# DLRM forward pass: embedding lookups, pairwise dot interactions, top MLP

A Trainium2 kernel in raw Bass, and a series of changes to it. Each change is traced through the code, then its result is given.

The batch of 2048 samples runs as 16 tiles of four 32-sample blocks. Rows of the large tables are gathered by indirect DMA into `X`, transposed by the tensor engine through `xt_ps` or by DMA through `planes` and `turned`, and moved by the scalar engine into `XT`, a ring of 17 blocks. The ten smallest tables, in group 0 the six smallest, are looked up group by group: the vector engine, helped by the scalar engine in the first two groups, builds one-hot rows from `ids_wide`, the tensor engine multiplies them with the tables into the bank that `hot_bank` names, and the scalar engine's `place_hot` copies the result into `XT`. The tensor engine then forms each sample's Gram matrix, the vector engine transposes and folds it, and three layers follow. Counting semaphores such as `hot_placed`, `gram_full`, `xt_moved` and `h1_moved` order the engines.

## The inputs

The reference program's inputs, by name, type and shape:

~~~text
r_bottom_output: float32 [2048, 128]
ids: int32 [2048, 26]
tbl_0: float32 [1250, 128]
tbl_1: float32 [12500, 128]
tbl_2: float32 [1250, 128]
tbl_3: float32 [12500, 128]
tbl_4: float32 [125000, 128]
tbl_5: float32 [1250, 128]
tbl_6: float32 [1000, 128]
tbl_7: float32 [1250, 128]
tbl_8: float32 [12500, 128]
tbl_9: float32 [1250, 128]
tbl_10: float32 [12500, 128]
tbl_11: float32 [12500, 128]
tbl_12: float32 [1250, 128]
tbl_13: float32 [12500, 128]
tbl_14: float32 [1000, 128]
tbl_15: float32 [12500, 128]
tbl_16: float32 [12500, 128]
tbl_17: float32 [1000, 128]
tbl_18: float32 [1250, 128]
tbl_19: float32 [1250, 128]
tbl_20: float32 [1000, 128]
tbl_21: float32 [1000, 128]
tbl_22: float32 [1250, 128]
tbl_23: float32 [1250, 128]
tbl_24: float32 [1250, 128]
tbl_25: float32 [1250, 128]
W_top1: float32 [479, 512]
b_top1: float32 [512]
W_top2: float32 [512, 256]
b_top2: float32 [256]
W_top3: float32 [256, 1]
~~~

## The kernel

This version passes the check below. Parts that the changes do not touch are left out, as marked.

~~~python
import concourse.bass as bass
import numpy as np
from concourse import mybir
from contextlib import ExitStack
P = 128
BATCH = 2048
TILES = BATCH // P
D = 128
TABLES = 26
SLOTS = TABLES + 1
PAD = 32
NG = SLOTS - 1
HALF = SLOTS // 2
PAIRS = SLOTS * (SLOTS - 1) // 2
N1, N2 = 512, 256
C1 = N1 // P
PARTS = 2
ALWAYS = 16
SOMETIMES = 4
HOT = TABLES - ALWAYS
HOT_BASE = HOT - SOMETIMES
FOUR = 4
BLOCKS = P // PAD
TILE_COLUMNS = BLOCKS * (1 + ALWAYS // FOUR)
BOTTOM_SLOT = ALWAYS + SOMETIMES
ROWS = 128
RING = 4
TURNED = 2
AHEAD = 2
SHARING = 2
KEPT = 17
STAGES = 5
ONEHOTS = 6
BOTTOMS = 6
PIECE_MAX = 4
BITE = 2
RUNS = 2
SPLIT_STEPS = 6
GROUPS_PER_BANK = 16
CHUNKS = [min(P, PAIRS - P * c) for c in range(-(-PAIRS // P))]
TAKEN = [8, 9, 9, 10, 9, 10, 9]
GROUPS = len(TAKEN)
STARTS = [sum(TAKEN[:n]) for n in range(GROUPS + 1)]
GROUP_OF = [n for n in range(GROUPS) for _ in range(TAKEN[n])]
WIDE = PAD * max(TAKEN)
LAST = BLOCKS * (TILES - 2)
HOTS = [HOT_BASE] + [HOT] * (GROUPS - 1)
THIRD = 3
LATE = HOTS.index(HOT)
FIRST = [sum(HOTS[:n]) for n in range(GROUPS + 1)]
LOOKUPS = [(n, u) for n in range(GROUPS) for u in range(HOTS[n])]
UNITS = []
for _t in range(TILES):
    if HOTS[GROUP_OF[BLOCKS * _t]] == HOT_BASE:
        UNITS.append((_t, None))
    UNITS += [(_t, _j) for _j in range(BLOCKS)]
UNITS_OF = {b: [n for n, (t, j) in enumerate(UNITS) if BLOCKS * t + (j or 0) == b] for b in range(TILES * BLOCKS)}
TURN_FROM, TURN_TO = 16, LAST + 1
BY_DMA = [n for b in range(TURN_FROM, TURN_TO) for n in UNITS_OF[b]]
DIRECT = [n for n in range(len(UNITS)) if n not in BY_DMA]
NTH = {n: k for order in (DIRECT, BY_DMA) for k, n in enumerate(order)}
JOBS = [(2 * m, 2 * m + 1) for m in range(TILES // 2 - 1)] + [(TILES - 2,), (TILES - 1,)]
JOB_OF = {t: (g, tiles.index(t)) for g, tiles in enumerate(JOBS) for t in tiles}
def fold_rows(k):
    ends = [0] + [-(-(HALF + P * (c + 1)) // NG) for c in range(len(CHUNKS) - 1)] + [HALF + 1]
    return ends[k], ends[k + 1]
def hot_slot(u):
    return BOTTOM_SLOT + 1 + u if u < HOT_BASE else ALWAYS + u - HOT_BASE
def pieces(chunks, most):
    return list(range(0, chunks, most)) + [chunks]
def kept(begin, end):
    out = []
    while begin < end:
        stop = min(end, (begin // KEPT + 1) * KEPT)
        out.append((begin, stop, slice(begin % KEPT, begin % KEPT + stop - begin)))
        begin = stop
    return out
def pick(rows):
    order = sorted(range(TABLES), key=lambda f: (rows[f], f))
    return order[:HOT], sorted(order[HOT:])
def features(hot, gathered):
    return [1 + f for f in gathered + hot[HOT_BASE:]] + [0] + [1 + f for f in hot[:HOT_BASE]]
def pair_row(a, b):
    f, g = min(a, b), max(a, b)
    return f * SLOTS - f * (f + 1) // 2 + g - f - 1
def folded_pairs():
    out = []
    for e in range(HALF, HALF + PAIRS):
        r, c = e // NG, e % NG
        if c >= HALF - r:
            out.append((HALF - r, c + 1))
        else:
            out.append((HALF + r, HALF + 1 + r + c))
    return out
def build(nc, table, rows_in, hot_ids, hot_tables, bottom_t, w1, b1, w2, row_vecs, out):
    fp32, fp32r, i16, i32 = mybir.dt.float32, mybir.dt.float32r, mybir.dt.int16, mybir.dt.int32
    ALU = mybir.AluOpType
    ACT = mybir.ActivationFunctionType
    HC = [t.shape[1] // D for t in hot_tables]
    HC_MAX = max(HC)
    PIECE = [pieces(c, PIECE_MAX) for c in HC]
    BITES = [pieces(c, BITE) for c in HC]
    FIRST_PIECE = [sum(len(p) - 1 for p in PIECE[:u]) for u in range(HOT + 1)]
    PIECE_OF = [(u, h) for u in range(HOT) for h in range(len(PIECE[u]) - 1)]
    ASKED = [(i, u, h) for i, (n, u) in enumerate(LOOKUPS) for h in range(len(BITES[u]) - 1)]
    FIRST_ASKED = [sum(1 for i, u, h in ASKED if LOOKUPS[i][0] < n) for n in range(GROUPS)]
    ASKED_AT = {(i, h): p for p, (i, u, h) in enumerate(ASKED)}
    LATE_PIECES = list(range(FIRST_PIECE[HOT_BASE], FIRST_PIECE[HOT]))
    PER_STEP = -(-len(LATE_PIECES) // SPLIT_STEPS)
    PRODUCTS = [[PARTS * sum(HC[:u]) for u in range(h + 1)] for h in HOTS]
    with ExitStack() as ctx:
        def sb(name, shape, dt=fp32):
            return ctx.enter_context(nc.sbuf_tensor(name, shape, dt))
        def ps(name, shape, dt=fp32):
            return ctx.enter_context(nc.psum_tensor(name, shape, dt))
        def sem(name):
            return ctx.enter_context(nc.semaphore(name))
        ident = sb("ident", [P, P])
        rows_sb = sb("rows_sb", [P, (TILES + 1) * TILE_COLUMNS], i32)
        idx = rows_sb[:, TILE_COLUMNS:(TILES + 1) * TILE_COLUMNS]
        X = sb("X", [P, RING, BLOCKS, D])
        planes = sb("planes", [P, TURNED, BLOCKS, 2, D], i16)
        turned = sb("turned", [P, TURNED, 2 * BLOCKS, P], i16)
        XT = sb("XT", [P, KEPT, PAD, SLOTS])
        ids_wide = sb("ids_wide", [ROWS, HOT, WIDE], i16)
        row_number = sb("row_number", [P, HC_MAX], i16)
        row_value = sb("row_value", [P, HC_MAX])
        minus_number = sb("minus_number", [P, HC_MAX], i16)
        minus_value = sb("minus_value", [P, HC_MAX])
        stage_sb = sb("stage_sb", [ROWS, STAGES * PIECE_MAX * D])
        stage = [stage_sb[:, PIECE_MAX * D * s:PIECE_MAX * D * (s + 1)] for s in range(STAGES)]
        tab = [sb(f"tab{u}", [ROWS, PARTS, HC[u] * D], fp32r) for u in range(HOT)]
        onehot = [sb(f"onehot{s}", [ROWS, BITE, WIDE], fp32r) for s in range(ONEHOTS)]
        bottomT = sb("bottomT", [P, BOTTOMS, P])
        Z = sb("Z", [P, NG, PAD])
# ... lines 136 to 143 left out
        ZT = [stage_sb[:, zt_at[s]:zt_at[s + 1]].rearrange("p (c t s) -> p c t s", t=2, s=P) for s in range(2)]
# ... lines 145 to 207 left out
        def wait(eng, s, value):
            if value > 0:
                eng.wait_ge(s, value)
        def hot_bank(i):
            if i < FIRST[THIRD]:
                return hot_ps[i % 2]
            return (hot_ps[0], hot_ps[1], xt_ps)[(i - FIRST[THIRD]) % 3]
        def width(n):
            return PAD * TAKEN[n]
        def last_bank(c):
            return (zt_ps, gram_ps[:, 0, :], gram_ps[:, 1, :])[c]
        def h1_bank(g, c):
            if g < len(JOBS) - 1:
                return h1_ps[:, 2 * P * (c % 2):2 * P * (c % 2) + P * len(JOBS[g])]
            return (h1_ps, hot_ps[0], hot_ps[1], xt_ps)[c][:, 0:P]
        def slice_of(b, begin=0, end=RUNS):
            n = GROUP_OF[b] + 1
            if n == GROUPS:
                return n, 0, 0
            at = RUNS * (b - STARTS[n - 1])
            slices = RUNS * TAKEN[n - 1]
            return n, PRODUCTS[n][-1] * (at + begin) // slices, PRODUCTS[n][-1] * (at + end) // slices
        def ended(b):
            n, low, high = slice_of(b)
            return [FIRST[n] + u for u in range(HOTS[n % GROUPS]) if low < PRODUCTS[n % GROUPS][u + 1] <= high]
        def placed_in(b):
            early = STARTS[GROUP_OF[b] + 2] - KEPT if GROUP_OF[b] + 2 <= GROUPS else 0
            if b < early:
                return []
            if b == early:
                return [i for k in range(STARTS[GROUP_OF[b]], b + 1) for i in ended(k)]
            return ended(b)
        def pieces_ended(b):
            n, low, high = slice_of(b)
            return [ASKED_AT[FIRST[n] + u, h] for u in range(HOTS[n % GROUPS]) for h in range(len(BITES[u]) - 1)
                    if low < PRODUCTS[n % GROUPS][u] + PARTS * BITES[u][h + 1] <= high]
        def is_shared(p):
            i, u, h = ASKED[p]
            return LOOKUPS[i][0] < SHARING and h == 1 and i > 0
        def shared_until(p):
            return sum(1 for k in range(p) if is_shared(k))
        def is_last(p):
            i, u, h = ASKED[p]
            return h == len(BITES[u]) - 2
        def asked_of(q):
            u, k = PIECE_OF[q]
            return [ASKED_AT[u, h] for h in range(len(BITES[u]) - 1) if PIECE[u][k] <= BITES[u][h] < PIECE[u][k + 1]]
        def wait_bottom(eng, t):
            eng.wait_ge(bottom_in[t // 2 % 3], 16 * (t // BOTTOMS + 1))
        @block.sync
        def _(sp):
            LOW = HOT // 2
            def turn(n):
                k = NTH[n]
                if k == 0:
                    sp.wait_ge(onehot_shared, shared_until(len(ASKED)))
                sp.wait_ge(planes_ready, k + 1)
                if k >= TURNED:
                    sp.wait_ge(xt_moved, BY_DMA[k - TURNED] + 1)
                sp.dma_start_transpose(turned[:, k % TURNED, :, :], planes[:, k % TURNED, :, :, :].rearrange("p k h d -> p (k h d)")
                                       ).then_inc(turned_in[k % TURNED], 16)
            def load_low_ids(n):
                sp.wait_ge(onehot_ready, ASKED_AT[FIRST[n - 1] + LOW, 0])
                if n <= SHARING:
                    sp.wait_ge(onehot_shared, shared_until(ASKED_AT[FIRST[n - 1] + LOW, 0]))
                sp.dma_start(ids_wide[:, 0:LOW, 0:width(n)],
                             hot_ids[n:n + 1, 0:LOW, 0:width(n)].to_broadcast([ROWS, LOW, width(n)])
                             ).then_inc(ids_low_in, 16)
            def load_high_ids(n):
                wait(sp, onehot_ready, ASKED_AT[FIRST[n], 0])
                if 0 < n <= SHARING:
                    sp.wait_ge(onehot_shared, shared_until(ASKED_AT[FIRST[n], 0]))
                sp.dma_start(ids_wide[:, LOW:HOTS[n], 0:width(n)],
                             hot_ids[n:n + 1, LOW:HOTS[n], 0:width(n)].to_broadcast([ROWS, HOTS[n] - LOW, width(n)])
                             ).then_inc(ids_high_in, 16)
            def load_piece(q):
                u, h = PIECE_OF[q]
                begin, end = PIECE[u][h], PIECE[u][h + 1]
                wait(sp, part1, q - STAGES + 1)
                sp.dma_start(stage[q % STAGES][:, 0:D * (end - begin)], hot_tables[u][:, D * begin:D * end]
                             ).then_inc(stage_in[q % STAGES], 16)
            def load_late(b):
                for q in LATE_PIECES[PER_STEP * b:PER_STEP * (b + 1)]:
                    load_piece(q)
            def turn_units(b):
                for n in UNITS_OF[b]:
                    if n in BY_DMA:
                        turn(n)
            def load_bottom(k):
                slot = k % (BOTTOMS // 2)
                if k >= BOTTOMS // 2:
                    sp.wait_ge(h1_full, C1 * (k - BOTTOMS // 2 + 1))
                    sp.wait_ge(bottom_placed, 2 * (k - BOTTOMS // 2 + 1))
                sp.dma_start(bottomT[:, 2 * slot:2 * slot + 2, :], bottom_t[:, 2 * k:2 * k + 2, :]
                             ).then_inc(bottom_in[slot], 16)
# ... lines 303 to 337 left out
        def _(pool):
# ... lines 339 to 352 left out
            for n, (t, j) in enumerate(UNITS):
# ... lines 354 to 360 left out
                for k in range(FOUR):
                    column = TILE_COLUMNS * t + (k if j is None else BLOCKS + FOUR * j + k)
                    pool.indirect_dma_start(X[:, n % RING, k, :], None, table,
                                            bass.IndirectOffsetOnAxis(idx[:, column:column + 1], 0)
                                            ).then_inc(gathered[n % RING], 16)
        @block.tensor
        def _(pe):
            def transposes(units):
                for n in units:
                    if n in DIRECT:
                        pe.wait_ge(gathered[n % RING], 16 * FOUR * (n // RING + 1))
                        if NTH[n] > 0:
                            pe.wait_ge(xt_moved, DIRECT[NTH[n] - 1] + 1)
                        for k in range(FOUR):
                            mm = pe.transpose(xt_ps[:, P * k:P * (k + 1)], X[:, n % RING, k, :], ident[:])
                        mm.then_inc(xt_full, 1)
            def gram(b, begin=0, end=RUNS):
                t, j = b // BLOCKS, b % BLOCKS
                if begin == 0:
                    pe.wait_ge(xt_moved, UNITS_OF[b][-1] + 1)
                    if b in STARTS:
                        pe.wait_ge(hot_placed, FIRST[GROUP_OF[b] + 1])
                    if j == 0:
                        pe.wait_ge(bottom_placed, t + 1)
                        wait(pe, z_ready, t)
                for pos in range(PAD * j + PAD * begin // RUNS, PAD * j + PAD * end // RUNS):
                    group, q = pos // 4, pos % 4
                    at = NG * (group % GROUPS_PER_BANK)
                    sample = XT[:, b % KEPT, pos % PAD, :]
                    mm = pe.matmul(gram_ps[PAD * q:PAD * q + SLOTS, group // GROUPS_PER_BANK, at:at + NG],
                                   sample, sample[:, 1:SLOTS], start=True, stop=True)
                if end == RUNS:
                    mm.then_inc(gram_full, 1)
            def lookups(n, begin, end):
                for at in range(begin, end):
                    u = sum(1 for p in PRODUCTS[n][1:] if p <= at)
                    i = FIRST[n] + u
                    c, part = (at - PRODUCTS[n][u]) // PARTS, (at - PRODUCTS[n][u]) % PARTS
                    if at == PRODUCTS[n][u]:
                        wait(pe, hot_placed, i - (1 if i < FIRST[3] + 2 else 2))
                    h = sum(1 for begin in BITES[u][1:] if begin <= c)
                    p = ASKED_AT[i, h]
                    if part == 0 and c == BITES[u][h]:
                        if n <= LATE and c in PIECE[u]:
                            pe.wait_ge(part0, FIRST_PIECE[u] + PIECE[u].index(c) + 1)
                            pe.wait_ge(part1, FIRST_PIECE[u] + PIECE[u].index(c) + 1)
                        pe.wait_ge(onehot_ready, p + 1)
                        if is_shared(p):
                            pe.wait_ge(onehot_shared, shared_until(p + 1))
                    mm = pe.matmul(hot_bank(i)[:, 0:width(n)], tab[u][:, part, D * c:D * (c + 1)],
                                   onehot[p % ONEHOTS][:, c - BITES[u][h], 0:width(n)],
                                   start=(c == 0 and part == 0), stop=(c == HC[u] - 1 and part == PARTS - 1))
                    if at + 1 == PRODUCTS[n][u + 1]:
                        mm.then_inc(hot_full, 1)
                    elif part == PARTS - 1 and c + 1 == BITES[u][h + 1]:
                        mm.then_inc(piece_used, 1)
            def z_transposes(t):
                pe.wait_ge(folded_all, t + 1)
                wait(pe, zt_moved, t)
                pairs = folded[:].rearrange("p r c -> p (r c)")[:, HALF:HALF + PAIRS]
                for c, k in enumerate(CHUNKS):
                    mm = pe.transpose(zt_ps[0:k, P * c:P * (c + 1)], pairs[:, P * c:P * c + k], ident[:])
                mm.then_inc(zt_full, 1)
            def layer1(g, c):
                tiles = JOBS[g]
# ... lines 426 to 434 left out
                pe.matmul(h1_bank(g, c), w1_sb[:, len(CHUNKS), P * c:P * (c + 1)],
                          bottomT[:, bottom:bottom + count, :], start=True, stop=False)
                for j, k in enumerate(CHUNKS):
                    mm = pe.matmul(h1_bank(g, c), w1_sb[0:k, j, P * c:P * (c + 1)],
                                   ZT[g % 2][0:k, j, 0:count, :], start=False, stop=(j == len(CHUNKS) - 1))
                mm.then_inc(h1_full, 1)
            def bottoms_last(begin, end):
                g = len(JOBS) - 1
                wait_bottom(pe, TILES - 1)
                pe.wait_ge(h1_moved, C1 * g)
                pe.wait_ge(hot_placed, len(LOOKUPS))
                if end == C1:
                    pe.wait_ge(xt_moved, len(UNITS))
                for c in range(begin, end):
                    pe.matmul(h1_bank(g, c), w1_sb[:, len(CHUNKS), P * c:P * (c + 1)],
                              bottomT[:, (TILES - 1) % BOTTOMS, :], start=True, stop=False)
            def z_transpose_last(c):
                k = CHUNKS[c]
                pe.wait_ge(last_folded, c + 1)
                if c == 0:
                    pe.wait_ge(zt_moved, TILES - 1)
                pairs = folded[:].rearrange("p r c -> p (r c)")[:, HALF:HALF + PAIRS]
                pe.transpose(last_bank(c)[0:k, 0:P], pairs[:, P * c:P * c + k], ident[:]).then_inc(last_turned, 1)
            def layer1_last(c, j):
                g = len(JOBS) - 1
                k = CHUNKS[j]
                if c == 0:
                    pe.wait_ge(last_moved, j + 1)
                mm = pe.matmul(h1_bank(g, c), w1_sb[0:k, j, P * c:P * (c + 1)], ZT[g % 2][0:k, j, 0, :],
                               start=False, stop=(j == len(CHUNKS) - 1))
                if j == len(CHUNKS) - 1:
                    mm.then_inc(h1_full, 1)
            def layer2(t, begin=0, end=C1):
                g = JOB_OF[t][0]
                if t == 0:
                    pe.wait_ge(w2_in, 16)
                if begin == 0:
                    wait(pe, h2_moved, t)
                for c in range(begin, end):
                    pe.wait_ge(h1_moved, C1 * g + c + 1)
                    mm = pe.matmul(h2_ps[:, 0:N2], h1T[:, c, P * (t % 2):P * (t % 2 + 1)], w2_sb[:, c, :],
                                   start=(c == 0), stop=(c == C1 - 1))
                if end == C1:
                    mm.then_inc(h2_full, 1)
            def mlp(t, j):
                g = t // 2 - 1
                if j == 1 and t > 0:
                    z_transposes(t - 1)
                if g >= 0:
                    if t % 2 == 0 and j >= 2:
                        layer1(g, j - 2)
                    if t % 2 == 1 and j < 2:
                        layer1(g, j + 2)
                    if t % 2 == 1 and j >= 2:
                        layer2(2 * g + j - 2)
            def step(b):
                t, j = b // BLOCKS, b % BLOCKS
                if t >= 2 and (t % 2 == 1 or j > 0):
                    lookups(*slice_of(b))
                    gram(b, 0, 1)
                    mlp(t, j)
                    gram(b, 1, RUNS)
                    transposes(UNITS_OF[b + 1])
                else:
                    for run in range(RUNS):
                        lookups(*slice_of(b, run, run + 1))
                        gram(b, run, run + 1)
                    transposes(UNITS_OF[b + 1][:-1])
                    mlp(t, j)
                    transposes(UNITS_OF[b + 1][-1:])
            def last_blocks():
                b, t = LAST - 1, TILES - 3
                lookups(*slice_of(b))
                pe.wait_ge(hot_placed, 1 + max(i for i in range(len(LOOKUPS)) if hot_bank(i) is xt_ps))
                transposes(UNITS_OF[b + 2])
                gram(b)
                mlp(t, BLOCKS - 1)
                b, t = LAST, TILES - 2
                gram(b)
                z_transposes(t - 1)
                gram(b + 1)
                transposes(UNITS_OF[b + 2])
                layer1(len(JOBS) - 3, 0)
                layer1(len(JOBS) - 3, 1)
                gram(b + 2)
                transposes(UNITS_OF[b + 3])
                layer1(len(JOBS) - 3, 2)
                layer1(len(JOBS) - 3, 3)
                layer2(t - 2)
                gram(b + 3)
                b, t = LAST + BLOCKS, TILES - 1
                transposes(UNITS_OF[b])
                layer2(t - 2)
                z_transposes(t - 1)
                gram(b)
                transposes(UNITS_OF[b + 1])
                layer1(len(JOBS) - 2, 0)
                layer1(len(JOBS) - 2, 1)
                gram(b + 1)
                transposes(UNITS_OF[b + 2])
                layer1(len(JOBS) - 2, 2)
                layer1(len(JOBS) - 2, 3)
                gram(b + 2)
                transposes(UNITS_OF[b + 3])
                bottoms_last(0, C1 - 1)
                gram(b + 3)
                layer2(t - 1, 0, C1 - 1)
                z_transpose_last(0)
                layer2(t - 1, C1 - 1, C1)
                z_transpose_last(1)
                bottoms_last(C1 - 1, C1)
                for c in range(C1):
                    layer1_last(c, 0)
                z_transpose_last(2)
                for c in range(C1):
                    for j in range(1, len(CHUNKS)):
                        layer1_last(c, j)
                layer2(t)
            pe.wait_ge(ident_ready, 1)
            pe.wait_ge(pads_zero, 1)
            pe.wait_ge(zt_pads_zero, 1)
            for u in range(HOT_BASE):
                lookups(0, PRODUCTS[0][u], PRODUCTS[0][u + 1])
                if u == 2:
                    transposes(UNITS_OF[0][:1])
                if u == 4:
                    transposes(UNITS_OF[0][1:])
            for b in range(LAST - 1):
                step(b)
            last_blocks()
        def move_direct(eng, copy, n):
            t, j = UNITS[n]
            eng.wait_ge(xt_full, NTH[n] + 1)
            if j is None:
                copy(XT[:, BLOCKS * t:BLOCKS * (t + 1), :, ALWAYS:ALWAYS + SOMETIMES],
                     xt_ps[:].rearrange("d (k s f) -> d k s f", s=PAD, f=FOUR)).then_inc(xt_moved, 1)
            else:
                b = BLOCKS * t + j
                wait(eng, gram_full, b - KEPT + 1)
                copy(XT[:, b % KEPT, :, 0:ALWAYS].rearrange("d s (k f) -> d s k f", f=FOUR),
                     xt_ps[:].rearrange("d (k s f) -> d s k f", s=PAD, f=FOUR)).then_inc(xt_moved, 1)
        def move_turned(eng, copy, n):
            t, j = UNITS[n]
            slot = NTH[n] % TURNED
            words = XT[:].bitcast(i16).rearrange("d b s (f h) -> d b s f h", h=2)
            eng.wait_ge(turned_in[slot], 16 * (NTH[n] // TURNED + 1))
            b = BLOCKS * t + j
            wait(eng, gram_full, b - KEPT + 1)
            for h in range(2):
                moved = copy(words[:, b % KEPT, :, 0:ALWAYS, h].rearrange("d s (k f) -> d s k f", f=FOUR),
                             turned[:, slot, h::2, :].rearrange("d k (s f) -> d s k f", f=FOUR))
            moved.then_inc(xt_moved, 1)
        @block.vector
        def _(dve):
            def one_hot(p):
                if p >= len(ASKED):
                    return
                i, u, h = ASKED[p]
                n = LOOKUPS[i][0]
                if p == 0:
                    dve.wait_ge(ids_first_in, 16)
                if h == 0 and u == (1 if n == 0 else 0):
                    dve.wait_ge(ids_low_in, 16 * (n + 1))
                if u == HOT // 2 and h == 0:
                    dve.wait_ge(ids_high_in, 16 * (n + 1))
                before = p - ONEHOTS
                if before >= 0 and is_last(before):
                    dve.wait_ge(hot_full, ASKED[before][0] + 1)
                elif before >= 0:
                    dve.wait_ge(piece_used, sum(1 for k in range(before + 1) if not is_last(k)))
                for c in range(BITES[u][h], BITES[u][h + 1] - (1 if is_shared(p) else 0)):
                    compared = dve.tensor_scalar(onehot[p % ONEHOTS][:, c - BITES[u][h], 0:width(n)],
                                                 ids_wide[:, u, 0:width(n)], row_value[:, c:c + 1], None, ALU.is_equal)
                compared.then_inc(onehot_ready, 1)
            def z_transpose(t):
                dve.wait_ge(gram_full, BLOCKS * (t + 1))
                wait(dve, folded_all, t)
                dve.transpose(Z[:].rearrange("p g (b m) -> p g b m", b=2),
                              gram_ps[:, :, 0:NG * GROUPS_PER_BANK].rearrange("p b (m g) -> p g b m", g=NG)
                              ).then_inc(z_ready, 1)
            def fold(t):
                dve.wait_ge(z_ready, t + 1)
                wait(dve, zt_full, t)
                dve.tensor_copy(folded[:], Z[:, :, HALF::-1].rearrange("p g f -> p f g")).then_inc(folded_high, 1)
                dve.wait_ge(folded_high, t + 1)
                first = PAD * (HALF - 1) + HALF + 1 + PAD + 1
                low = Z[:].rearrange("p g f -> p (g f)")[:, first:first + (PAD + 1) * (HALF - 1)]
                dve.copy_predicated(folded[:, 1:HALF, 0:HALF - 1], fill_mask[:].bitcast(i32),
                                    low.rearrange("p (r c) -> p r c", c=PAD + 1)[:, :, 0:HALF - 1]
                                    ).then_inc(folded_all, 1)
            def fold_last(k):
# ... lines 626 to 631 left out
                dve.wait_ge(last_copied, k + 1)
                first = PAD * (HALF - 1) + HALF + 1 + PAD + 1
                low = Z[:].rearrange("p g f -> p (g f)")[:, first:first + (PAD + 1) * (HALF - 1)]
                low = low.rearrange("p (r c) -> p r c", c=PAD + 1)
                r, e = max(begin, 1), min(end, HALF)
                dve.copy_predicated(folded[:, r:e, 0:HALF - 1], fill_mask[:, r - 1:e - 1, :].bitcast(i32),
                                    low[:, r - 1:e - 1, 0:HALF - 1]).then_inc(last_folded, 1)
            def move_zt(t):
                g, at = JOB_OF[t]
                dve.wait_ge(zt_full, t + 1)
                if t == 0:
                    dve.wait_ge(part1, FIRST_PIECE[HOT])
                wait(dve, h1_full, C1 * (g - 1))
                dve.tensor_copy(ZT[g % 2][:, :, at, :],
                                zt_ps[:, 0:len(CHUNKS) * P].rearrange("p (c s) -> p c s", s=P)).then_inc(zt_moved, 1)
            def layer3(t):
                if t == 0:
                    dve.wait_ge(vecs_in, 16)
                dve.wait_ge(h2_full, t + 1)
                wait(dve, prod_done, t)
                dve.tensor_tensor(h2[:], h2_ps[:, 0:N2], vec_sb[:, 0, :], ALU.add).then_inc(h2_moved, 1)
                dve.wait_ge(h2_moved, t + 1)
                dve.scalar_tensor_tensor(h2[:], h2[:], 0.0, vec_sb[:, 1, :], ALU.max, ALU.mult,
                                         accum_out=y[:, t:t + 1]).then_inc(prod_done, 1)
            def split_second(q):
                u, h = PIECE_OF[q]
                at = slice(D * PIECE[u][h], D * PIECE[u][h + 1])
                dve.wait_ge(part0, q + 1)
                dve.tensor_tensor(tab[u][:, 1, at], stage[q % STAGES][:, 0:at.stop - at.start], tab[u][:, 0, at],
                                  ALU.subtract).then_inc(part1, 1)
            def step(b):
                t, j = b // BLOCKS, b % BLOCKS
                if j == 0 and t > 0:
                    z_transpose(t - 1)
                if j == 2 and 0 < t < TILES - 2:
                    move_zt(t - 1)
                freed = pieces_ended(b)
                for p in freed[:1]:
                    one_hot(p + ONEHOTS)
                if 3 <= t < TILES - 2 and t % 2 == 1 and j == 3:
                    layer3(t - 3)
                for p in freed[1:]:
                    one_hot(p + ONEHOTS)
                if j == 0 and t > 0:
                    fold(t - 1)
                for q in LATE_PIECES[PER_STEP * b:PER_STEP * (b + 1)]:
                    split_second(q)
                if t >= 4 and t % 2 == 0 and j == 0:
                    if t == TILES - 2:
                        move_zt(t - 1)
                    layer3(t - 3)
                if t == TILES - 2 and j == 2:
                    layer3(t - 2)
                if t == TILES - 1 and j == 0:
                    move_zt(t - 1)
                    layer3(t - 2)
# ... lines 688 to 695 left out
            dve.wait_ge(rows_counted, 1)
            dve.tensor_copy(row_value[:], row_number[:]).then_inc(row_values, 1)
            dve.wait_ge(minus_counted, 1)
            dve.tensor_copy(minus_value[:], minus_number[:]).then_inc(minus_values, 1)
# ... lines 700 to 715 left out
        def _(act):
            def moves(b):
                for n in UNITS_OF.get(b, []):
                    if n in DIRECT:
                        move_direct(act, nc.scalar.copy, n)
                    else:
                        move_turned(act, nc.scalar.copy, n)
            def split_words(units):
                for n in units:
                    if n in BY_DMA:
                        k = NTH[n]
                        act.wait_ge(gathered[n % RING], 16 * FOUR * (n // RING + 1))
                        if k >= TURNED:
                            act.wait_ge(turned_in[k % TURNED], 16 * (k // TURNED))
                        act.copy(planes[:, k % TURNED, :, :, :],
                                 X[:, n % RING, :, :].bitcast(i16).rearrange("p k (d h) -> p k h d", h=2)
                                 ).then_inc(planes_ready, 1)
            def place_hot(i):
                n, u = LOOKUPS[i]
                act.wait_ge(hot_full, i + 1)
                wait(act, gram_full, STARTS[n + 1] - KEPT)
                for begin, end, at in kept(STARTS[n], STARTS[n + 1]):
                    columns = slice(PAD * (begin - STARTS[n]), PAD * (end - STARTS[n]))
                    placed = act.copy(XT[:, at, :, hot_slot(u)],
                                      hot_bank(i)[:, columns].rearrange("d (b s) -> d b s", s=PAD))
                placed.then_inc(hot_placed, 1)
            def place_bottom(t):
                if t == TILES:
                    return
                wait(act, gram_full, BLOCKS * (t + 1) - KEPT)
                wait_bottom(act, t)
                bottoms = bottomT[:, t % BOTTOMS, :].rearrange("d (q g) -> d g q", q=4)
                for begin, end, at in kept(BLOCKS * t, BLOCKS * (t + 1)):
                    rows = slice(PAD // 4 * (begin - BLOCKS * t), PAD // 4 * (end - BLOCKS * t))
                    placed = act.copy(XT[:, at, :, BOTTOM_SLOT].rearrange("d b (g q) -> d (b g) q", q=4), bottoms[:, rows, :])
                placed.then_inc(bottom_placed, 1)
            def relu(g, c):
                tiles = JOBS[g]
                act.wait_ge(h1_full, C1 * g + (c + 1 if g == len(JOBS) - 1 else c - c % 2 + 2))
                if c == 0:
                    wait(act, h2_full, tiles[0] if len(tiles) == 2 else tiles[0] - 1)
                if g == 0 and c == 0:
                    act.wait_ge(part1, FIRST_PIECE[HOT])
                at = P * (tiles[0] % 2)
                act.activation(h1T[:, c, at:at + P * len(tiles)], h1_bank(g, c), ACT.Relu,
                               bias=b1_sb[:, c:c + 1]).then_inc(h1_moved, 1)
            def split_first(q):
                u, h = PIECE_OF[q]
                at = slice(D * PIECE[u][h], D * PIECE[u][h + 1])
                act.wait_ge(stage_in[q % STAGES], 16 * (q // STAGES + 1))
                act.copy(tab[u][:, 0, at], stage[q % STAGES][:, 0:at.stop - at.start]).then_inc(part0, 1)
            def relus(t, j):
                g = t // 2 - 1
                if t < TILES - 2 and g >= 0 and t % 2 == 1 and j % 2 == 0:
                    relu(g, j)
                    relu(g, j + 1)
            def step(b):
                t, j = b // BLOCKS, b % BLOCKS
                relus(t, j)
                placed = placed_in(b)
                for i in placed[:1]:
                    place_hot(i)
                split_words(UNITS_OF.get(b + AHEAD, []))
                for p in pieces_ended(b):
                    one_hot_share(p + ONEHOTS)
                for i in placed[1:]:
                    place_hot(i)
                if j == 2:
                    place_bottom(t + 1)
                for q in LATE_PIECES[PER_STEP * b:PER_STEP * (b + 1)]:
                    split_first(q)
                moves(b + 1)
            def last_blocks():
                b = LAST
                moves(b + 1)
                moves(b + 2)
                relu(len(JOBS) - 3, 0)
                relu(len(JOBS) - 3, 1)
                moves(b + 3)
                relu(len(JOBS) - 3, 2)
                relu(len(JOBS) - 3, 3)
                place_bottom(TILES - 1)
                b = LAST + BLOCKS
                moves(b)
                moves(b + 1)
                relu(len(JOBS) - 2, 0)
                relu(len(JOBS) - 2, 1)
                moves(b + 2)
                relu(len(JOBS) - 2, 2)
                relu(len(JOBS) - 2, 3)
                moves(b + 3)
                for k in range(len(CHUNKS)):
                    act.wait_ge(last_turned, k + 1)
                    act.copy(ZT[(len(JOBS) - 1) % 2][0:CHUNKS[k], k, 0, :], last_bank(k)[0:CHUNKS[k], 0:P]
                             ).then_inc(last_moved, 1)
                for c in range(C1):
                    relu(len(JOBS) - 1, c)
            LOW = HOT // 2
# ... lines 814 to 819 left out
            def one_hot_share(p):
                if p >= len(ASKED) or not is_shared(p):
                    return
                i, u, h = ASKED[p]
                n, c = LOOKUPS[i][0], BITES[u][h + 1] - 1
                if n == 0 and u == 1:
                    act.wait_ge(minus_values, 1)
                if u == (1 if n == 0 else 0):
                    act.wait_ge(ids_low_in, 16 * (n + 1))
                if u == HOT // 2:
                    act.wait_ge(ids_high_in, 16 * (n + 1))
                before = p - ONEHOTS
                if before >= 0 and is_last(before):
                    act.wait_ge(hot_full, ASKED[before][0] + 1)
                elif before >= 0:
                    act.wait_ge(piece_used, sum(1 for k in range(before + 1) if not is_last(k)))
                wait(act, onehot_shared, shared_until(p))
                act.activation(distance[:, 0:width(n)], ids_wide[:, u, 0:width(n)], ACT.Abs, bias=minus_value[:, c:c + 1]
                               ).then_inc(distance_ready, 1)
                act.wait_ge(distance_ready, shared_until(p) + 1)
                act.activation(onehot[p % ONEHOTS][:, c - BITES[u][h], 0:width(n)], distance[:, 0:width(n)], ACT.Relu,
                               bias=1.0, scale=-1.0).then_inc(onehot_shared, 1)
# ... lines 842 to 857 left out
            place_bottom(0)
            for b in range(LAST):
                step(b)
            last_blocks()
def kernel(**inputs):
# ... lines 863 to 869 left out
    pos = _np.arange(P)
    lane = PAD * (pos % 4) + pos // 4
    sample = lane[None, :] * TILES + _np.arange(TILES)[:, None]
    listed = rest + hot[HOT_BASE:]
    starts = _np.cumsum([0] + [tables[f].shape[0] for f in listed])[:-1].astype(_np.int32)
    wanted = ids[sample][:, :, listed].reshape(TILES, BLOCKS, PAD, TILE_COLUMNS // BLOCKS, FOUR)
    always = wanted[:, :, :, :-1].transpose(2, 4, 0, 1, 3).reshape(P, TILES, ALWAYS)
    extra = wanted[:, :, :, -1].transpose(2, 3, 0, 1).reshape(P, TILES, BLOCKS)
    columns = _np.concatenate([extra, always], axis=2).reshape(P, TILES * TILE_COLUMNS)
    lists = starts.reshape(TILE_COLUMNS // BLOCKS, FOUR).T
    lists = _np.concatenate([_np.repeat(lists[:, -1:], BLOCKS, axis=1), _np.tile(lists[:, :-1], (1, BLOCKS))], axis=1)
    starts = _np.tile(lists, (PAD, 1))
    hot_ids = _np.zeros((GROUPS, HOT, WIDE), _np.int16)
    blocks = ids[sample][:, :, hot].reshape(TILES * BLOCKS, PAD, HOT)
    for n in range(GROUPS):
        hot_ids[n, :, :PAD * TAKEN[n]] = blocks[STARTS[n]:STARTS[n + 1]].reshape(-1, HOT).T
    feature = features(hot, rest)
    pairs = [pair_row(feature[a], feature[b]) for a, b in folded_pairs()]
    order = pairs + [0] * (P * len(CHUNKS) - PAIRS) + [PAIRS + d for d in range(D)]
    w1 = _np.asarray(inputs["W_top1"])[order].reshape(len(CHUNKS) + 1, P, N1).transpose(1, 0, 2)
    host = {
        "table": _np.concatenate([tables[f] for f in listed], axis=0),
        "rows": _np.concatenate([starts, columns], axis=1),
        "hot_ids": hot_ids,
        "bottom_t": _np.asarray(inputs["r_bottom_output"]).reshape(P, TILES, D).transpose(2, 1, 0),
        "w1": w1,
        "b1": _np.asarray(inputs["b_top1"]).reshape(C1, P).T,
        "w2": _np.asarray(inputs["W_top2"]).reshape(C1, P, N2).transpose(1, 0, 2),
        "vecs": _np.stack([_np.asarray(inputs["b_top2"]), _np.asarray(inputs["W_top3"])[:, 0]])[None],
    }
    for u, f in enumerate(hot):
        padded = _np.pad(tables[f], ((0, -tables[f].shape[0] % ROWS), (0, 0)))
        host[f"hot{u}"] = padded.reshape(-1, ROWS, D).transpose(1, 0, 2).reshape(ROWS, -1)
    nc = _bacc.Bacc("TRN2", target_bir_lowering=False, num_devices=1, dynamic_dma_scratch_size=2048)
    arrays, dram = {}, {}
    for name, a in host.items():
        a = _np.ascontiguousarray(a)
        arrays[f"in_{name}_dram"] = a
        dram[name] = nc.dram_tensor(f"in_{name}_dram", a.shape, _mybir.dt.from_np(a.dtype), kind="ExternalInput").ap()
    out = nc.dram_tensor("out_0_dram", (P, TILES), _mybir.dt.float32, kind="ExternalOutput").ap()
    build(nc, dram["table"], dram["rows"], dram["hot_ids"], [dram[f"hot{u}"] for u in range(HOT)],
          dram["bottom_t"], dram["w1"], dram["b1"], dram["w2"], dram["vecs"], out)
    r = _run(nc, [arrays], core_ids=[0])
    return _np.asarray(r.results[0]["out_0_dram"]).reshape(BATCH, 1)
~~~

## The check

Each version is built for the chip and then run in the instruction-level simulator with its race detector on. The run must end, and the outputs must be finite and agree with the reference within bounds. A version can fail by a data race (a PSUM bank conflict among them), a semaphore race, a deadlock, NaN or inf, wrong values, a read of memory that it has not written, or a refusal by the build. The simulator fills memory that was never written with NaN and refuses most reads of bytes that still belong to an earlier tile.

## Change 1, to the kernel above

~~~diff
--- before.py
+++ after.py
@@ -48,7 +48,8 @@
 THIRD = 3
 LATE = HOTS.index(HOT)
 FIRST = [sum(HOTS[:n]) for n in range(GROUPS + 1)]
-LOOKUPS = [(n, u) for n in range(GROUPS) for u in range(HOTS[n])]
+ORDER = [list(range(HOTS[n])) if n < 2 else list(range(HOT))[::-1] for n in range(GROUPS)]
+LOOKUPS = [(n, u) for n in range(GROUPS) for u in ORDER[n]]
 UNITS = []
 for _t in range(TILES):
     if HOTS[GROUP_OF[BLOCKS * _t]] == HOT_BASE:
@@ -107,7 +108,7 @@
     ASKED_AT = {(i, h): p for p, (i, u, h) in enumerate(ASKED)}
     LATE_PIECES = list(range(FIRST_PIECE[HOT_BASE], FIRST_PIECE[HOT]))
     PER_STEP = -(-len(LATE_PIECES) // SPLIT_STEPS)
-    PRODUCTS = [[PARTS * sum(HC[:u]) for u in range(h + 1)] for h in HOTS]
+    PRODUCTS = [[PARTS * sum(HC[u] for u in order[:k]) for k in range(len(order) + 1)] for order in ORDER]
     with ExitStack() as ctx:
         def sb(name, shape, dt=fp32):
             return ctx.enter_context(nc.sbuf_tensor(name, shape, dt))
@@ -229,7 +230,7 @@
             return n, PRODUCTS[n][-1] * (at + begin) // slices, PRODUCTS[n][-1] * (at + end) // slices
         def ended(b):
             n, low, high = slice_of(b)
-            return [FIRST[n] + u for u in range(HOTS[n % GROUPS]) if low < PRODUCTS[n % GROUPS][u + 1] <= high]
+            return [FIRST[n] + k for k in range(HOTS[n % GROUPS]) if low < PRODUCTS[n % GROUPS][k + 1] <= high]
         def placed_in(b):
             early = STARTS[GROUP_OF[b] + 2] - KEPT if GROUP_OF[b] + 2 <= GROUPS else 0
             if b < early:
@@ -239,8 +240,8 @@
             return ended(b)
         def pieces_ended(b):
             n, low, high = slice_of(b)
-            return [ASKED_AT[FIRST[n] + u, h] for u in range(HOTS[n % GROUPS]) for h in range(len(BITES[u]) - 1)
-                    if low < PRODUCTS[n % GROUPS][u] + PARTS * BITES[u][h + 1] <= high]
+            return [ASKED_AT[FIRST[n] + k, h] for k, u in enumerate(ORDER[n % GROUPS]) for h in range(len(BITES[u]) - 1)
+                    if low < PRODUCTS[n % GROUPS][k] + PARTS * BITES[u][h + 1] <= high]
         def is_shared(p):
             i, u, h = ASKED[p]
             return LOOKUPS[i][0] < SHARING and h == 1 and i > 0
@@ -393,10 +394,10 @@
                     mm.then_inc(gram_full, 1)
             def lookups(n, begin, end):
                 for at in range(begin, end):
-                    u = sum(1 for p in PRODUCTS[n][1:] if p <= at)
-                    i = FIRST[n] + u
-                    c, part = (at - PRODUCTS[n][u]) // PARTS, (at - PRODUCTS[n][u]) % PARTS
-                    if at == PRODUCTS[n][u]:
+                    k = sum(1 for p in PRODUCTS[n][1:] if p <= at)
+                    i, u = FIRST[n] + k, ORDER[n][k]
+                    c, part = (at - PRODUCTS[n][k]) // PARTS, (at - PRODUCTS[n][k]) % PARTS
+                    if at == PRODUCTS[n][k]:
                         wait(pe, hot_placed, i - (1 if i < FIRST[3] + 2 else 2))
                     h = sum(1 for begin in BITES[u][1:] if begin <= c)
                     p = ASKED_AT[i, h]
@@ -410,7 +411,7 @@
                     mm = pe.matmul(hot_bank(i)[:, 0:width(n)], tab[u][:, part, D * c:D * (c + 1)],
                                    onehot[p % ONEHOTS][:, c - BITES[u][h], 0:width(n)],
                                    start=(c == 0 and part == 0), stop=(c == HC[u] - 1 and part == PARTS - 1))
-                    if at + 1 == PRODUCTS[n][u + 1]:
+                    if at + 1 == PRODUCTS[n][k + 1]:
                         mm.then_inc(hot_full, 1)
                     elif part == PARTS - 1 and c + 1 == BITES[u][h + 1]:
                         mm.then_inc(piece_used, 1)
@@ -502,10 +503,18 @@
                     transposes(UNITS_OF[b + 1][:-1])
                     mlp(t, j)
                     transposes(UNITS_OF[b + 1][-1:])
+            def half_tile(b):
+                t, j = b // BLOCKS, b % BLOCKS
+                lookups(*slice_of(b))
+                lookups(*slice_of(b + 1))
+                gram(b)
+                gram(b + 1)
+                mlp(t, j)
+                mlp(t, j + 1)
             def last_blocks():
                 b, t = LAST - 1, TILES - 3
                 lookups(*slice_of(b))
-                pe.wait_ge(hot_placed, 1 + max(i for i in range(len(LOOKUPS)) if hot_bank(i) is xt_ps))
+                pe.wait_ge(hot_placed, len(LOOKUPS) - 2)
                 transposes(UNITS_OF[b + 2])
                 gram(b)
                 mlp(t, BLOCKS - 1)
@@ -559,8 +568,11 @@
                     transposes(UNITS_OF[0][:1])
                 if u == 4:
                     transposes(UNITS_OF[0][1:])
-            for b in range(LAST - 1):
+            for b in range(TURN_FROM):
                 step(b)
+            for b in range(TURN_FROM, LAST - 2, 2):
+                half_tile(b)
+            step(LAST - 2)
             last_blocks()
         def move_direct(eng, copy, n):
             t, j = UNITS[n]
@@ -593,9 +605,10 @@
                 n = LOOKUPS[i][0]
                 if p == 0:
                     dve.wait_ge(ids_first_in, 16)
-                if h == 0 and u == (1 if n == 0 else 0):
+                k = i - FIRST[n]
+                if h == 0 and k == (1 if n == 0 else 0):
                     dve.wait_ge(ids_low_in, 16 * (n + 1))
-                if u == HOT // 2 and h == 0:
+                if k == HOT // 2 and h == 0:
                     dve.wait_ge(ids_high_in, 16 * (n + 1))
                 before = p - ONEHOTS
                 if before >= 0 and is_last(before):
@@ -604,7 +617,7 @@
                     dve.wait_ge(piece_used, sum(1 for k in range(before + 1) if not is_last(k)))
                 for c in range(BITES[u][h], BITES[u][h + 1] - (1 if is_shared(p) else 0)):
                     compared = dve.tensor_scalar(onehot[p % ONEHOTS][:, c - BITES[u][h], 0:width(n)],
-                                                 ids_wide[:, u, 0:width(n)], row_value[:, c:c + 1], None, ALU.is_equal)
+                                                 ids_wide[:, k, 0:width(n)], row_value[:, c:c + 1], None, ALU.is_equal)
                 compared.then_inc(onehot_ready, 1)
             def z_transpose(t):
                 dve.wait_ge(gram_full, BLOCKS * (t + 1))
@@ -882,7 +895,7 @@
     hot_ids = _np.zeros((GROUPS, HOT, WIDE), _np.int16)
     blocks = ids[sample][:, :, hot].reshape(TILES * BLOCKS, PAD, HOT)
     for n in range(GROUPS):
-        hot_ids[n, :, :PAD * TAKEN[n]] = blocks[STARTS[n]:STARTS[n + 1]].reshape(-1, HOT).T
+        hot_ids[n, :HOTS[n], :PAD * TAKEN[n]] = blocks[STARTS[n]:STARTS[n + 1]].reshape(-1, HOT).T[ORDER[n]]
     feature = features(hot, rest)
     pairs = [pair_row(feature[a], feature[b]) for a, b in folded_pairs()]
     order = pairs + [0] * (P * len(CHUNKS) - PAIRS) + [PAIRS + d for d in range(D)]
~~~

From group 2 on, hot lookups and their id rows run in reverse table order, `half_tile` pairs blocks, and `last_blocks` waits for `hot_placed` of `len(LOOKUPS) - 2`. Two things are to be checked: whether the lookups `half_tile` issues ahead of `gram(b)` wait only on placements that need no later gram, and whether every `xt_ps` lookup is placed before `transposes(UNITS_OF[b + 2])` writes that bank.

Placing group 3 needs `gram_full` of `STARTS[4] - KEPT` = 19, hence `gram(18)`. `half_tile(18)` first issues slices 18 and 19, up to 6/18 of that group's products. Lookups 26, 27 and 28 wait for 25, 26 and 26 placements, none of group 3; lookup 29 waits for 27. It stands behind the three largest tables, so the pair is clear once these hold a third. Later groups reach 6/20 or less, which the three largest of ten always cover.

`hot_bank` gives `xt_ps` to lookups 28, 31 and so on up to 64, the 65th placement; the wait asks for 64. Lookups 64 and 65 are now tables 1 and 0. Slice 54 is the last tenth of the products, and table 0, the smallest of ten unequal tables, holds less. Lookup 64 therefore ends in slice 54.

In the scalar engine's `step(54)`, `relu(5, 3)` precedes `place_hot(64)`, so the `h1_moved` wait of `layer2(10)` does not cover the copy. The transposes' `xt_moved` wait of 18 names block 15. Nothing orders their write of `xt_ps` behind the copy's read.

Verdict: it fails with a data race.

Result: the version failed with a data race.

~~~text
PsumBankConflict: PSUM bank conflict (core 0): PE WRITE(xt_ps) and the earlier Activation READ(xt_ps) both use PSUM bank 0, partitions 0-31, and nothing orders them: the earlier instruction is Activation instruction #320 and engine PE is only synchronized with Activation instructions through #319. Two engines may not access one 2048-byte PSUM bank within the same 32-partition quadrant at the same time, reads included and whether or not their bytes overlap (here partitions 0-127 on Activation and 0-127 on PE): the bank is one single-ported RAM per partition and the hardware does not arbitrate. On trn2 the NEFF runs to completion and NRT reports TRAINIUM_NC_ERROR_TYPE_PSUM_COLLISION (NRT_EXEC_COMPLETED_WITH_ERR, code 1004), a colliding read can return corrupted data and a colliding Activation or DVE write is mostly dropped; measured for every pairing of a PE write, an Activation read or write and a DVE read or write in one block, clean across quadrants and across banks. Order the two with a semaphore wait, or put them on different banks. (neuron-cc's scheduler fences such pairs, in a pass concourse does not run; Tile serializes the accesses to each PSUM bank.)
[cut]
~~~

## Change 2, to the kernel above

~~~diff
--- before.py
+++ after.py
@@ -38,7 +38,7 @@
 SPLIT_STEPS = 6
 GROUPS_PER_BANK = 16
 CHUNKS = [min(P, PAIRS - P * c) for c in range(-(-PAIRS // P))]
-TAKEN = [8, 9, 9, 10, 9, 10, 9]
+TAKEN = [8, 9, 9, 9, 9, 10, 10]
 GROUPS = len(TAKEN)
 STARTS = [sum(TAKEN[:n]) for n in range(GROUPS + 1)]
 GROUP_OF = [n for n in range(GROUPS) for _ in range(TAKEN[n])]
@@ -230,13 +230,6 @@
         def ended(b):
             n, low, high = slice_of(b)
             return [FIRST[n] + u for u in range(HOTS[n % GROUPS]) if low < PRODUCTS[n % GROUPS][u + 1] <= high]
-        def placed_in(b):
-            early = STARTS[GROUP_OF[b] + 2] - KEPT if GROUP_OF[b] + 2 <= GROUPS else 0
-            if b < early:
-                return []
-            if b == early:
-                return [i for k in range(STARTS[GROUP_OF[b]], b + 1) for i in ended(k)]
-            return ended(b)
         def pieces_ended(b):
             n, low, high = slice_of(b)
             return [ASKED_AT[FIRST[n] + u, h] for u in range(HOTS[n % GROUPS]) for h in range(len(BITES[u]) - 1)
@@ -505,7 +498,7 @@
             def last_blocks():
                 b, t = LAST - 1, TILES - 3
                 lookups(*slice_of(b))
-                pe.wait_ge(hot_placed, 1 + max(i for i in range(len(LOOKUPS)) if hot_bank(i) is xt_ps))
+                pe.wait_ge(hot_placed, len(LOOKUPS) - 2)
                 transposes(UNITS_OF[b + 2])
                 gram(b)
                 mlp(t, BLOCKS - 1)
@@ -772,13 +765,12 @@
             def step(b):
                 t, j = b // BLOCKS, b % BLOCKS
                 relus(t, j)
-                placed = placed_in(b)
-                for i in placed[:1]:
+                for i in ended(b)[:1]:
                     place_hot(i)
                 split_words(UNITS_OF.get(b + AHEAD, []))
                 for p in pieces_ended(b):
                     one_hot_share(p + ONEHOTS)
-                for i in placed[1:]:
+                for i in ended(b)[1:]:
                     place_hot(i)
                 if j == 2:
                     place_bottom(t + 1)
~~~

`TAKEN` is redistributed, `placed_in` gives way to `ended(b)`, and `last_blocks` waits for `hot_placed` of `len(LOOKUPS) - 2`. Two things are to be checked: whether the `gram_full` count each `place_hot` awaits is reachable before that step's `moves(b + 1)`, and whether every `xt_ps` lookup is placed before `transposes(UNITS_OF[b + 2])` writes the bank.

`STARTS` becomes 0, 8, 17, 26, 35, 44, 54, 64. Group 5 is looked up in blocks 35 to 43, and its `place_hot` waits for `gram_full` of `STARTS[6] - KEPT` = 37, the increment of `gram(36)`. Slice 35 is a ninth of the products; lookup 46, the smallest of ten tables, holds at most a tenth, so `ended(35)` contains it. The scalar engine thus calls `place_hot(46)` in `step(35)`, whose last line is `moves(b + 1)`, here `moves(36)`.

`gram(36)` first waits for `xt_moved` of 39, since block 36 is unit 38, and only `moves(36)` supplies that. The tensor engine completes `gram(35)`, leaving `gram_full` at 36, and waits for the move; the scalar engine waits for 37 ahead of the move. Groups 2 to 4 need 9, 18 and 27, the first block of their stretch, already moved.

At the second place, 54 is now in `STARTS`, so `gram(54)` waits for `hot_placed` of 66 ahead of `last_blocks`. That bank would be free, but execution stops at block 36.

Verdict: it deadlocks.

Result: the version deadlocked.

~~~text
DeadlockException: Deadlock detected!
simulate(): machine quiescent with 15 timeline(s) still parked — deadlock:
  Core 0: ACT waits for PE, PE waits for ACT.
  Core 0: ACT is stuck at I-7184 (TensorCopy, kernel.py:732): gram_full (Sem147) is 36 and must be >= 37. PE I-3881 (Matmult, kernel.py:383) would add 1, but comes 36 instructions after I-3844, where PE is stuck; 27 more instructions would a
~~~

## Change 3, to the kernel above

~~~diff
--- before.py
+++ after.py
@@ -38,7 +38,7 @@
 SPLIT_STEPS = 6
 GROUPS_PER_BANK = 16
 CHUNKS = [min(P, PAIRS - P * c) for c in range(-(-PAIRS // P))]
-TAKEN = [8, 9, 9, 10, 9, 10, 9]
+TAKEN = [8, 9, 9, 9, 9, 10, 10]
 GROUPS = len(TAKEN)
 STARTS = [sum(TAKEN[:n]) for n in range(GROUPS + 1)]
 GROUP_OF = [n for n in range(GROUPS) for _ in range(TAKEN[n])]
~~~

The change redistributes the blocks among the lookup groups in `TAKEN`, which moves `STARTS` and everything derived from it. Two things are to be checked: whether `XT` columns of a group are overwritten only after the grams that read them, and whether the lookups issued before the gram that `place_hot` awaits can all start with the banks that `hot_bank` gives them.

`place_hot` for group `n` writes blocks up to `STARTS[n + 1] - 1` in a ring of 17, so the last block it overwrites is `STARTS[n + 1] - 18`. Its wait for `gram_full` of `STARTS[n + 1] - KEPT` covers exactly the grams through that block. The first place holds for any `TAKEN`.

Group 6 needs `STARTS[7] - KEPT` = 47, the increment of `gram(46)`. Its lookups now run in blocks 44 to 53. `step(46)` has `t` = 11, so it issues its whole slice before `gram(46)`; by then 6 of 20 parts are issued, three tenths of the products. `pick` sorts the tables by rows, so the three smallest of ten unequal tables hold less, and lookup 59 starts no later than slice 46.

Lookups 56, 57 and 58 fill `hot_ps[0]`, `hot_ps[1]` and `xt_ps`. Lookup 59 takes `hot_ps[0]` again and waits for `hot_placed` of 59 - 2 = 57, while 56 are placed. The 57th is `place_hot(56)`, which waits for `gram(46)`; `gram(46)` stands behind lookup 59. The circle is closed.

Verdict: it deadlocks.

Result: the version deadlocked.

~~~text
DeadlockException: Deadlock detected!
simulate(): machine quiescent with 10 timeline(s) still parked — deadlock:
  Core 0: ACT waits for PE, PE waits for ACT.
  Core 0: ACT is stuck at I-7336 (TensorCopy, kernel.py:739): gram_full (Sem147) is 46 and must be >= 47. PE I-4536 (Matmult, kernel.py:390) would add 1, but comes 43 instructions after I-4487, where PE is stuck; 17 more instructions would add to it.
  Core 0: PE is stuck at I-4487 (EventSemaphore, just before kernel.py:410): hot_placed (Sem140) is 56 and must be >= 57. ACT I-7336 (TensorCopy, kernel.py:739) would add 1, but ACT is stuck at it; 9 more instructions would add to it.
[cut]
~~~

## Change 4, to the kernel above

~~~diff
--- before.py
+++ after.py
@@ -502,10 +502,18 @@
                     transposes(UNITS_OF[b + 1][:-1])
                     mlp(t, j)
                     transposes(UNITS_OF[b + 1][-1:])
+            def half_tile(b):
+                t, j = b // BLOCKS, b % BLOCKS
+                lookups(*slice_of(b))
+                lookups(*slice_of(b + 1))
+                gram(b)
+                gram(b + 1)
+                mlp(t, j)
+                mlp(t, j + 1)
             def last_blocks():
                 b, t = LAST - 1, TILES - 3
                 lookups(*slice_of(b))
-                pe.wait_ge(hot_placed, 1 + max(i for i in range(len(LOOKUPS)) if hot_bank(i) is xt_ps))
+                pe.wait_ge(hot_placed, len(LOOKUPS) - 2)
                 transposes(UNITS_OF[b + 2])
                 gram(b)
                 mlp(t, BLOCKS - 1)
~~~

The change defines a function `half_tile` in the tensor block and makes `last_blocks` wait for `hot_placed` of `len(LOOKUPS) - 2` instead of a count computed from `hot_bank`. Two things are to be checked: whether the instruction streams are otherwise unchanged with `half_tile` defined, and whether every lookup held in `xt_ps` has been copied out when `transposes(UNITS_OF[b + 2])` writes it.

`half_tile` is only defined; the tensor block still runs `for b in range(LAST - 1):` with `step(b)`, and no printed line calls the new function. The instructions of all engines stay as they were except for one wait value.

`hot_bank` gives `xt_ps` to lookups 28, 31 and so on up to 64. A count of 64 covers lookups 0 to 63, so lookup 64 needs another edge. Slice 54 is the last tenth of group 6's products, and lookup 65 is table 9, the largest of ten, with at least a tenth. Lookup 64 therefore ends by slice 53, and the scalar engine issues `place_hot(64)` no later than `step(53)`.

Its `step(54)` opens with `relu(5, 2)` and `relu(5, 3)`, the 24th increment of `h1_moved`. The Trainium skill's page "PSUM — Partial Sum Buffer" states that ScalarE's queue is strict FIFO. On the tensor engine, `step(54)` runs `layer2(10)`, which waits for `h1_moved` of 4 * 5 + 4 = 24 ahead of `last_blocks`. The copy of lookup 64 thus precedes the transposes.

Verdict: it passes the check.

Result: the version passed the check.

## Change 5, on top of change 4

This one passes the check and is taken as given; later changes start from it.

~~~diff
--- before.py
+++ after.py
@@ -48,7 +48,8 @@
 THIRD = 3
 LATE = HOTS.index(HOT)
 FIRST = [sum(HOTS[:n]) for n in range(GROUPS + 1)]
-LOOKUPS = [(n, u) for n in range(GROUPS) for u in range(HOTS[n])]
+ORDER = [list(range(HOTS[n])) if n < 2 else list(range(HOT))[::-1] for n in range(GROUPS)]
+LOOKUPS = [(n, u) for n in range(GROUPS) for u in ORDER[n]]
 UNITS = []
 for _t in range(TILES):
     if HOTS[GROUP_OF[BLOCKS * _t]] == HOT_BASE:
@@ -107,7 +108,7 @@
     ASKED_AT = {(i, h): p for p, (i, u, h) in enumerate(ASKED)}
     LATE_PIECES = list(range(FIRST_PIECE[HOT_BASE], FIRST_PIECE[HOT]))
     PER_STEP = -(-len(LATE_PIECES) // SPLIT_STEPS)
-    PRODUCTS = [[PARTS * sum(HC[:u]) for u in range(h + 1)] for h in HOTS]
+    PRODUCTS = [[PARTS * sum(HC[u] for u in order[:k]) for k in range(len(order) + 1)] for order in ORDER]
     with ExitStack() as ctx:
         def sb(name, shape, dt=fp32):
             return ctx.enter_context(nc.sbuf_tensor(name, shape, dt))
@@ -239,8 +240,8 @@
             return ended(b)
         def pieces_ended(b):
             n, low, high = slice_of(b)
-            return [ASKED_AT[FIRST[n] + u, h] for u in range(HOTS[n % GROUPS]) for h in range(len(BITES[u]) - 1)
-                    if low < PRODUCTS[n % GROUPS][u] + PARTS * BITES[u][h + 1] <= high]
+            return [ASKED_AT[FIRST[n] + k, h] for k, u in enumerate(ORDER[n % GROUPS]) for h in range(len(BITES[u]) - 1)
+                    if low < PRODUCTS[n % GROUPS][k] + PARTS * BITES[u][h + 1] <= high]
         def is_shared(p):
             i, u, h = ASKED[p]
             return LOOKUPS[i][0] < SHARING and h == 1 and i > 0
@@ -393,10 +394,10 @@
                     mm.then_inc(gram_full, 1)
             def lookups(n, begin, end):
                 for at in range(begin, end):
-                    u = sum(1 for p in PRODUCTS[n][1:] if p <= at)
-                    i = FIRST[n] + u
-                    c, part = (at - PRODUCTS[n][u]) // PARTS, (at - PRODUCTS[n][u]) % PARTS
-                    if at == PRODUCTS[n][u]:
+                    k = sum(1 for p in PRODUCTS[n][1:] if p <= at)
+                    i, u = FIRST[n] + k, ORDER[n][k]
+                    c, part = (at - PRODUCTS[n][k]) // PARTS, (at - PRODUCTS[n][k]) % PARTS
+                    if at == PRODUCTS[n][k]:
                         wait(pe, hot_placed, i - (1 if i < FIRST[3] + 2 else 2))
                     h = sum(1 for begin in BITES[u][1:] if begin <= c)
                     p = ASKED_AT[i, h]
@@ -410,7 +411,7 @@
                     mm = pe.matmul(hot_bank(i)[:, 0:width(n)], tab[u][:, part, D * c:D * (c + 1)],
                                    onehot[p % ONEHOTS][:, c - BITES[u][h], 0:width(n)],
                                    start=(c == 0 and part == 0), stop=(c == HC[u] - 1 and part == PARTS - 1))
-                    if at + 1 == PRODUCTS[n][u + 1]:
+                    if at + 1 == PRODUCTS[n][k + 1]:
                         mm.then_inc(hot_full, 1)
                     elif part == PARTS - 1 and c + 1 == BITES[u][h + 1]:
                         mm.then_inc(piece_used, 1)
@@ -513,7 +514,7 @@
             def last_blocks():
                 b, t = LAST - 1, TILES - 3
                 lookups(*slice_of(b))
-                pe.wait_ge(hot_placed, len(LOOKUPS) - 2)
+                pe.wait_ge(hot_placed, 1 + max(i for i in range(len(LOOKUPS)) if hot_bank(i) is xt_ps))
                 transposes(UNITS_OF[b + 2])
                 gram(b)
                 mlp(t, BLOCKS - 1)
@@ -567,8 +568,11 @@
                     transposes(UNITS_OF[0][:1])
                 if u == 4:
                     transposes(UNITS_OF[0][1:])
-            for b in range(LAST - 1):
+            for b in range(TURN_FROM):
                 step(b)
+            for b in range(TURN_FROM, LAST - 2, 2):
+                half_tile(b)
+            step(LAST - 2)
             last_blocks()
         def move_direct(eng, copy, n):
             t, j = UNITS[n]
@@ -601,9 +605,10 @@
                 n = LOOKUPS[i][0]
                 if p == 0:
                     dve.wait_ge(ids_first_in, 16)
-                if h == 0 and u == (1 if n == 0 else 0):
+                k = i - FIRST[n]
+                if h == 0 and k == (1 if n == 0 else 0):
                     dve.wait_ge(ids_low_in, 16 * (n + 1))
-                if u == HOT // 2 and h == 0:
+                if k == HOT // 2 and h == 0:
                     dve.wait_ge(ids_high_in, 16 * (n + 1))
                 before = p - ONEHOTS
                 if before >= 0 and is_last(before):
@@ -612,7 +617,7 @@
                     dve.wait_ge(piece_used, sum(1 for k in range(before + 1) if not is_last(k)))
                 for c in range(BITES[u][h], BITES[u][h + 1] - (1 if is_shared(p) else 0)):
                     compared = dve.tensor_scalar(onehot[p % ONEHOTS][:, c - BITES[u][h], 0:width(n)],
-                                                 ids_wide[:, u, 0:width(n)], row_value[:, c:c + 1], None, ALU.is_equal)
+                                                 ids_wide[:, k, 0:width(n)], row_value[:, c:c + 1], None, ALU.is_equal)
                 compared.then_inc(onehot_ready, 1)
             def z_transpose(t):
                 dve.wait_ge(gram_full, BLOCKS * (t + 1))
@@ -890,7 +895,7 @@
     hot_ids = _np.zeros((GROUPS, HOT, WIDE), _np.int16)
     blocks = ids[sample][:, :, hot].reshape(TILES * BLOCKS, PAD, HOT)
     for n in range(GROUPS):
-        hot_ids[n, :, :PAD * TAKEN[n]] = blocks[STARTS[n]:STARTS[n + 1]].reshape(-1, HOT).T
+        hot_ids[n, :HOTS[n], :PAD * TAKEN[n]] = blocks[STARTS[n]:STARTS[n + 1]].reshape(-1, HOT).T[ORDER[n]]
     feature = features(hot, rest)
     pairs = [pair_row(feature[a], feature[b]) for a, b in folded_pairs()]
     order = pairs + [0] * (P * len(CHUNKS) - PAIRS) + [PAIRS + d for d in range(D)]
~~~

## Change 6, on top of change 5

~~~diff
--- before.py
+++ after.py
@@ -230,7 +230,7 @@
             return n, PRODUCTS[n][-1] * (at + begin) // slices, PRODUCTS[n][-1] * (at + end) // slices
         def ended(b):
             n, low, high = slice_of(b)
-            return [FIRST[n] + u for u in range(HOTS[n % GROUPS]) if low < PRODUCTS[n % GROUPS][u + 1] <= high]
+            return [FIRST[n] + k for k in range(HOTS[n % GROUPS]) if low < PRODUCTS[n % GROUPS][k + 1] <= high]
         def placed_in(b):
             early = STARTS[GROUP_OF[b] + 2] - KEPT if GROUP_OF[b] + 2 <= GROUPS else 0
             if b < early:
@@ -617,7 +617,7 @@
                     dve.wait_ge(piece_used, sum(1 for k in range(before + 1) if not is_last(k)))
                 for c in range(BITES[u][h], BITES[u][h + 1] - (1 if is_shared(p) else 0)):
                     compared = dve.tensor_scalar(onehot[p % ONEHOTS][:, c - BITES[u][h], 0:width(n)],
-                                                 ids_wide[:, k, 0:width(n)], row_value[:, c:c + 1], None, ALU.is_equal)
+                                                 ids_wide[:, u, 0:width(n)], row_value[:, c:c + 1], None, ALU.is_equal)
                 compared.then_inc(onehot_ready, 1)
             def z_transpose(t):
                 dve.wait_ge(gram_full, BLOCKS * (t + 1))
@@ -895,7 +895,7 @@
     hot_ids = _np.zeros((GROUPS, HOT, WIDE), _np.int16)
     blocks = ids[sample][:, :, hot].reshape(TILES * BLOCKS, PAD, HOT)
     for n in range(GROUPS):
-        hot_ids[n, :HOTS[n], :PAD * TAKEN[n]] = blocks[STARTS[n]:STARTS[n + 1]].reshape(-1, HOT).T[ORDER[n]]
+        hot_ids[n, :, :PAD * TAKEN[n]] = blocks[STARTS[n]:STARTS[n + 1]].reshape(-1, HOT).T
     feature = features(hot, rest)
     pairs = [pair_row(feature[a], feature[b]) for a, b in folded_pairs()]
     order = pairs + [0] * (P * len(CHUNKS) - PAIRS) + [PAIRS + d for d in range(D)]
~~~

The change indexes `ids_wide` by table `u` again, stores `hot_ids` rows in table order, and renames the variable in `ended`. Two things are to be checked: whether the `ids_low_in` and `ids_high_in` waits in `one_hot` cover the row each comparison reads, and whether `load_low_ids` and `load_high_ids` overwrite only rows whose comparisons for the previous group are done.

`ORDER[2]` runs from 9 to 0, so group 2's first lookup, 16, has `k` = 0 and `u` = 9. Its comparison now reads `ids_wide[:, u, 0:width(n)]`, row 9. Rows 5 to 9 are written by `load_high_ids(2)`, whose completion brings `ids_high_in` to 48. The waits in `one_hot` still go by `k`: at `k` = 0 the vector engine waits for `ids_low_in` of 48, and only at `k` = 5 for `ids_high_in` of 48. Its last wait on `ids_high_in` was 32, in group 1.

`load_high_ids(2)` itself waits for `onehot_ready` of `ASKED_AT[16, 0]`, every comparison before lookup 16, so the DMA can start only when the comparisons ahead of that lookup's are done. Nothing orders the read of row 9 behind the write.

At the second place, `load_high_ids` waits for the whole previous group and is safe. `load_low_ids(3)` waits only for the comparisons through lookup 20, in group 2 tables 9 to 5, then overwrites rows 0 to 4, which lookups 21 to 25 still read. That second fault comes later; lookup 16 meets the first.

Verdict: it fails with a data race.

Result: the version failed with a data race.

~~~text
RaceCondition: Single-core race (core 0)
READ(ids_wide) without proper synchronization with prior op WRITE(ids_wide) that updates ids_high_in to 48, but this READ only waited on ids_high_in >= 32. The prior op is SDMA packets on HWDGE queue of SP (qSPDynamicHW) engines 0,1,2,3,4,5,6,7,8,9,10,11,12,13,14,15 (#38 on engine 0).
Prior Instruction I-118 :  SP DMACopy wait:S[onehot_shared]>=15 out=[dt.int16@ids_wide_set+1600:[[3200, 128], [320, 5], [1, 288]]] in=[dt.int16@in_hot_ids_dram_set+8000:[[0, 128], [320, 5], [1, 288]]] queue=qSPDynamicHW mode=Copy oob_is_err=True cce_op=AluOpType.bypass single_packet=False ant_dge_precooked=True  update:S[ids_high_in]+=16
[cut]
~~~
